# A change to a kernel

A Trainium2 kernel in Tile for eight cores. Each change is traced through the code before it is run; then its result is given, and at the end why.

## The inputs

From the reference program:

~~~python
kernel_name = 'mk_macaron_d2_jaxref_r8_9ac717'
~~~

The reference program's inputs, by name, type and shape, before any split over the cores:

~~~text
L0_attn_x: bfloat16 [1, 2048, 128]
L0_attn_Wq: bfloat16 [128, 128]
L0_attn_bq: bfloat16 [128]
L0_attn_Wk: bfloat16 [128, 128]
L0_attn_bk: bfloat16 [128]
L0_attn_Wv: bfloat16 [128, 128]
L0_attn_bv: bfloat16 [128]
L0_attn_Wo: bfloat16 [128, 128]
L0_attn_bo: bfloat16 [128]
L0_attn_qk_scale: bfloat16 [1, 1, 1, 1]
L0_ffn_gate_W: bfloat16 [8, 128]
L0_ffn_expert_W: bfloat16 [8, 128, 128]
L0_ffn_out_W: bfloat16 [128, 128]
L1_attn_Wqkv: bfloat16 [384, 128]
L1_attn_bqkv: bfloat16 [384]
L1_attn_Wout: bfloat16 [128, 128]
L1_attn_bout: bfloat16 [128]
L1_ffn_group_centroids: bfloat16 [8, 128]
L1_ffn_expert_centroids: bfloat16 [32, 128]
L1_ffn_bias: bfloat16 [32]
L1_ffn_wg: bfloat16 [32, 128, 256]
L1_ffn_wu: bfloat16 [32, 128, 256]
L1_ffn_wd: bfloat16 [32, 256, 128]
L1_ffn_sg: bfloat16 [128, 256]
L1_ffn_su: bfloat16 [128, 256]
L1_ffn_sd: bfloat16 [256, 128]
~~~

## The kernel

This version passes the check below.

~~~python
import contextlib
import ml_dtypes
import numpy as np
from concourse import bass, mybir
F32 = mybir.dt.float32
BF = mybir.dt.bfloat16
ACT = mybir.ActivationFunctionType
ALU = mybir.AluOpType
AX = mybir.AxisListType
CORES = [list(range(8))]
CAP = 320.0
SAFE = 60.0
KV = 286
NT = 4
NU = 8
def input_shard_spec():
    return {}
def _consts():
    p = np.arange(128)
    ident = np.eye(128, dtype=np.float32)
    tri = (p[:, None] < p[None, :]).astype(np.float32)
    hm = np.stack([p // 8 == j for j in (0, 1, 2, 3, 8, 9, 10, 11)] + [(p // 8) % 8 == j for j in (4, 5, 6, 7)], 1).astype(np.float32)
    cb = np.concatenate([ident, tri, np.ones((128, 128), np.float32), hm], 1)
    inv = (1.0 / 10000.0 ** (np.arange(0, 8, 2, dtype=np.float32) / np.float32(8))).astype(np.float32)
    per = np.zeros((8, 128, 32), np.float32)
    d = np.arange(8)
    sign = np.where(d < 4, -1.0, 1.0).astype(np.float32)
    for r in range(8):
        for h in range(2):
            pos = (h * 1024 + r * 128 + p).astype(np.float32)
            fr = pos[:, None] * inv[d % 4][None, :]
            per[r, :, h * 8:h * 8 + 8] = np.cos(fr)
            per[r, :, 16 + h * 8:24 + h * 8] = np.sin(fr) * sign[None, :]
    low = (np.arange(8)[None, :] < np.arange(8)[:, None]).astype(np.float32)
    low = np.repeat(low[:, None, :, None], 128, 3)
    return cb, per, low
def kernel(tc, ins, outs):
    nc = tc.nc
    V, S, G, T = nc.vector, nc.scalar, nc.gpsimd, nc.tensor
    pid = nc.sync.partition_id()
    cb_np, per_np, low_np = _consts()
    cb_d = nc.inline_tensor(cb_np.astype(ml_dtypes.bfloat16), name="cb_const")
    per_d = nc.inline_tensor(per_np, name="per_const")
    low_d = nc.inline_tensor(low_np.astype(ml_dtypes.bfloat16), name="low_const")
    with contextlib.ExitStack() as es:
        cp = es.enter_context(tc.sbuf_pool(name="cp", bufs=1))
        wk = es.enter_context(tc.sbuf_pool(name="wk", bufs=2))
        ptp = es.enter_context(tc.sbuf_pool(name="ptp", bufs=6))
        qd = es.enter_context(tc.sbuf_pool(name="qd", bufs=4))
        sp = es.enter_context(tc.psum_pool(name="sp", bufs=2))
        op = es.enter_context(tc.psum_pool(name="op", bufs=1))
        gp = es.enter_context(tc.psum_pool(name="gp", bufs=2))
        yp = es.enter_context(tc.psum_pool(name="yp", bufs=1))
        def ct(shape, dt, name):
            return cp.tile(shape, dt, name=name, tag=name)
        def wt(shape, dt, name):
            return wk.tile(shape, dt, name=name, tag=name)
        ctag = ["g"]
        act_free = [True]
        evac2 = [True]
        def pt_(shape, dt, name):
            if ctag[0] == "g":
                return gp.tile(shape, dt, name=name, tag="g")
            return sps_(shape, dt, name) if ctag[0] == "sps" else oacc_(shape, dt, name)
        def oacc_(shape, dt, name):
            t = op.tile([128, 1024 if dt == BF else 512], dt, name=name, tag="oacc")
            return view(t, shape)
        def sps_(shape, dt, name):
            t = sp.tile([128, 2048 if dt == BF else 1024], dt, name=name, tag="sps")
            return view(t, shape)
        def view(t, shape):
            n = int(np.prod(shape[1:]))
            v = t[0:shape[0], 0:n]
            if len(shape) == 3:
                v = v.rearrange("p (a b) -> p a b", b=shape[2])
            elif len(shape) == 4:
                v = v.rearrange("p (a b c) -> p a b c", b=shape[2], c=shape[3])
            elif len(shape) == 5:
                v = v.rearrange("p (a b c d) -> p a b c d", b=shape[2], c=shape[3], d=shape[4])
            return v
        xin = ct([128, 2, 128], BF, "xin")
        nc.sync.dma_start(out=xin[:], in_=ins["L0_attn_x"].rearrange("b (h r p) d -> r p (b h) d", h=2, p=128)[bass.ds(pid, 1)].rearrange("r p h d -> (r p) h d"))
        cbt = ct([128, 396], BF, "cbt")
        S.dma_start(out=cbt[:], in_=cb_d[:, :])
        identb, tri, onesb, hmaskb = cbt[:, 0:128], cbt[:, 128:256], cbt[:, 256:384], cbt[:, 384:396]
        gw = ct([8, 128], BF, "gw")
        S.dma_start(out=gw[:], in_=ins["L0_ffn_gate_W"][:, :])
        ow = ct([128, 128], BF, "ow")
        S.dma_start(out=ow[:], in_=ins["L0_ffn_out_W"][:, :])
        ew = ct([128, 2, 128], BF, "ew")
        S.dma_start(out=ew[:], in_=ins["L0_ffn_expert_W"][0:2, :, :].rearrange("e h d -> h e d"))
        wqkv0 = ct([128, 3, 128], BF, "wqkv0")
        for i, n in enumerate(["Wq", "Wk", "Wv"]):
            nc.sync.dma_start(out=wqkv0[:, i, :], in_=ins["L0_attn_" + n][:, :])
        brow0 = ct([1, 3, 128], BF, "brow0")
        for i, n in enumerate(["bq", "bk", "bv"]):
            S.dma_start(out=brow0[:, i, :], in_=ins["L0_attn_" + n].rearrange("(o n) -> o n", o=1))
        qsc = ct([1, 1], BF, "qsc")
        nc.sync.dma_start(out=qsc[:], in_=ins["L0_attn_qk_scale"].rearrange("a b c d -> (a b c) d"))
        bo_row = ct([1, 2, 128], BF, "bo_row")
        nc.sync.dma_start(out=bo_row[:, 0, :], in_=ins["L0_attn_bo"].rearrange("(o n) -> o n", o=1))
        nc.sync.dma_start(out=bo_row[:, 1, :], in_=ins["L1_attn_bout"].rearrange("(o n) -> o n", o=1))
        per = ct([128, 32], F32, "per")
        nc.sync.dma_start(out=per[:], in_=per_d[bass.ds(pid, 1), :, :].rearrange("a p f -> (a p) f"))
        low = ct([1, 8, 128], BF, "low")
        nc.sync.dma_start(out=low[:], in_=low_d[bass.ds(pid, 1)].rearrange("a o r f -> (a o) r f"))
        wo0 = ct([128, 128], BF, "wo0")
        nc.sync.dma_start(out=wo0[:], in_=ins["L0_attn_Wo"][:, :])
        cen = ct([40, 128], BF, "cen")
        nc.sync.dma_start(out=cen[0:8, :], in_=ins["L1_ffn_group_centroids"][:, :])
        nc.sync.dma_start(out=cen[8:40, :], in_=ins["L1_ffn_expert_centroids"][:, :])
        eb_row = ct([1, 32], BF, "eb_row")
        nc.sync.dma_start(out=eb_row[:], in_=ins["L1_ffn_bias"].rearrange("(o n) -> o n", o=1))
        w1 = ct([128, 3, 128], BF, "w1")
        nc.sync.dma_start(out=w1[:], in_=ins["L1_attn_Wqkv"].rearrange("(s p) i -> p s i", p=128))
        brow1 = ct([1, 3, 128], BF, "brow1")
        nc.sync.dma_start(out=brow1[:], in_=ins["L1_attn_bqkv"].rearrange("(o s n) -> o s n", o=1, s=3))
        wo1 = ct([128, 128], BF, "wo1")
        nc.sync.dma_start(out=wo1[:], in_=ins["L1_attn_Wout"][:, :])
        sgw = ct([128, 256], BF, "sgw")
        suw = ct([128, 256], BF, "suw")
        sdw = ct([128, 2, 128], BF, "sdw")
        nc.sync.dma_start(out=sgw[:], in_=ins["L1_ffn_sg"][:, :])
        nc.sync.dma_start(out=suw[:], in_=ins["L1_ffn_su"][:, :])
        nc.sync.dma_start(out=sdw[:], in_=ins["L1_ffn_sd"].rearrange("(p c) d -> p c d", c=2))
        wgt = ct([128, 32, 256], BF, "wgt")
        wut = ct([128, 32, 256], BF, "wut")
        wdt = ct([128, 32, 2, 128], BF, "wdt")
        mhalf = ct([128, 1], F32, "mhalf")
        G.memset(mhalf[:], -0.5)
        onesf = ct([1, 128], F32, "onesf")
        G.memset(onesf[:], 1.0)
        xs = [ct([128, 128], F32, "x%d" % h) for h in range(2)]
        identf = ct([128, 128], F32, "identf")
        G.tensor_copy(identf[:], identb)
        kvs = [[ct([128, KV], BF, "kv%d%d" % (l, h)) for h in range(2)] for l in range(2)]
        for l in range(2):
            for h in range(2):
                G.memset(kvs[l][h][:, 128:KV], 1.0)
        gwT = ct([128, 8], F32, "gwT")
        Amat = ct([128, 2, 128], BF, "Amat")
        w1T = ct([128, 3, 128], BF, "w1T")
        wo1T = ct([128, 128], BF, "wo1T")
        cenT = ct([128, 40], F32, "cenT")
        ebb = ct([128, 32], F32, "ebb")
        biasb = [ct([128, 128], F32, "bias%d" % l) for l in range(2)]
        qsb = ct([128, 1], F32, "qsb")
        hmask = ct([128, 12, 128], BF, "hmask")
        cntas = [[ct([1, 8, 33], BF, "cnta%d%d" % (l, h)) for h in range(2)] for l in range(2)]
        kvas = [[ct([128, 8, KV], BF, "kva%d%d" % (l, h)) for h in range(2)] for l in range(2)]
        qms = [[ct([128, 12, 128], BF, "qm%d" % h) for h in range(2)]] * 2
        def layernorm(x, need_f32, need_norm=False, tag="xtb"):
            st = wt([128, 6], F32, "st")
            mv = wt([128, 2], F32, "mv")
            V.bn_stats(st[:], x[:])
            V.bn_aggr(mv[:], st[:])
            rs = wt([128, 1], F32, "rs")
            ve = wt([128, 1], F32, "ve")
            V.tensor_scalar_add(ve[:], mv[:, 1:2], 1e-5)
            G.tensor_tensor(out=rs[:], in0=ve[:], in1=mhalf[:], op=ALU.pow)
            dt = F32 if need_f32 else BF
            xl = wt([128, 128], dt, "xl%d" % need_f32)
            V.tensor_scalar(out=xl[:], in0=x[:], scalar1=mv[:, 0:1], scalar2=rs[:], op0=ALU.subtract, op1=ALU.mult)
            ps = pt_([128, 128], dt, "lnps")
            T.transpose(ps[:], xl[:], identf[:] if need_f32 else identb)
            xtb = wt([128, 128], BF, "%s%d" % (tag, need_f32))
            xtf = rn = None
            if need_f32:
                xtf = wt([128, 128], F32, "xtf")
                V.tensor_copy(xtf[:], ps[:])
                if evac2[0]:
                    S.copy(xtb[:], ps[:])
                else:
                    V.tensor_copy(xtb[:], ps[:])
            else:
                V.tensor_copy(xtb[:], ps[:])
            if need_norm:
                n2 = wt([128, 1], F32, "n2")
                V.tensor_tensor(out=n2[:], in0=rs[:], in1=rs[:], op=ALU.mult)
                V.scalar_tensor_tensor(out=n2[:], in0=mv[:, 1:2], scalar=128.0, in1=n2[:], op0=ALU.mult, op1=ALU.mult)
                rn = wt([128, 1], F32, "rn")
                G.tensor_tensor(out=rn[:], in0=n2[:], in1=mhalf[:], op=ALU.pow)
                V.tensor_scalar_min(rn[:], rn[:], 1e12)
            return xtb, xtf, rn
        def ffn0(h, by_tanh=False):
            x = xs[h]
            xtb, xtf, _ = layernorm(x, True)
            yield
            lg = pt_([128, 8], F32, "lg")
            T.matmul(lg[:], lhsT=xtf[:], rhs=gwT[:], start=True, stop=True)
            o = pt_([128, 2, 128], F32, "ffo")
            T.matmul(o[:], lhsT=xtb[:], rhs=Amat[:], start=True, stop=True)
            mx = wt([128, 1], F32, "mx")
            V.tensor_reduce(out=mx[:], in_=lg[:], axis=AX.X, op=ALU.max, negate=True)
            ex = wt([128, 8], F32, "ex")
            sm = wt([128, 1], F32, "sm")
            if by_tanh:
                V.tensor_scalar_mul(mx[:], mx[:], 0.5)
                S.activation(ex[:], lg[:], ACT.Tanh, bias=mx[:], scale=0.5)
                den = wt([128, 8], F32, "den")
                V.tensor_scalar(out=den[:], in0=ex[:], scalar1=-1.0, scalar2=1.0, op0=ALU.mult, op1=ALU.add)
                V.reciprocal(den[:], den[:])
                V.scalar_tensor_tensor(out=ex[:], in0=ex[:], scalar=1.0, in1=den[:], op0=ALU.add, op1=ALU.mult)
                yield
                V.tensor_reduce(out=sm[:], in_=ex[:], axis=AX.X, op=ALU.add)
            else:
                S.activation(ex[:], lg[:], ACT.Exp, bias=mx[:], accum_out=sm[:])
                yield
            thr = wt([128, 1], F32, "thr")
            V.tensor_scalar_mul(thr[:], sm[:], 0.3)
            V.reciprocal(sm[:], sm[:])
            gt = wt([128, 8], F32, "gt")
            cn = wt([128, 2], F32, "cn")
            V.tensor_scalar(out=gt[:], in0=ex[:], scalar1=thr[:], scalar2=0.0, op0=ALU.is_gt, op1=ALU.add, accum_out=cn[:, 1:2])
            V.tensor_scalar(out=cn[:, 0:1], in0=cn[:, 1:2], scalar1=-1.0, scalar2=8.0, op0=ALU.mult, op1=ALU.add)
            cs = wt([128, 2], F32, "cs")
            V.scalar_tensor_tensor(out=cs[:], in0=ex[:, 0:2], scalar=sm[:], in1=cn[:], op0=ALU.mult, op1=ALU.mult)
            for e in range(2):
                V.scalar_tensor_tensor(out=x[:], in0=o[:, e, :], scalar=cs[:, e:e + 1], in1=x[:], op0=ALU.mult, op1=ALU.add)
            yield
        def qkv(l, h):
            x = xs[h]
            xtb, _, _ = layernorm(x, False)
            yield
            pq = pt_([128, 3, 128], F32, "pq")
            T.matmul(pq[:], lhsT=xtb[:], rhs=(wqkv0 if l == 0 else w1T)[:], start=True, stop=False)
            T.matmul(pq[:], lhsT=onesb[0:1, :], rhs=(brow0 if l == 0 else brow1)[:], start=False, stop=True)
            kv = kvs[l][h]
            qn = wt([128, 2, 128], BF, "qn")
            qk3 = pq[:, 0:2, :].rearrange("p s (h d) -> p (s h) d", d=8)
            qn3 = qn[:].rearrange("p s (h d) -> p (s h) d", d=8)
            if l == 0:
                sq = wt([128, 256], F32, "sq")
                S.activation(sq[:], pq[:, 0:2, :].rearrange("p s d -> p (s d)"), ACT.Square)
                nr = wt([128, 32], F32, "nr")
                V.tensor_reduce(out=nr[:], in_=sq[:].rearrange("p (h d) -> p h d", d=8), axis=AX.X, op=ALU.add)
                S.activation(nr[:], nr[:], ACT.Sqrt)
                V.tensor_scalar_add(nr[:], nr[:], 1e-6)
                V.reciprocal(nr[:], nr[:])
                V.tensor_scalar_mul(nr[:, 0:16], nr[:, 0:16], qsb[:])
                V.tensor_tensor(out=qn3, in0=qk3, in1=nr[:].unsqueeze(2).to_broadcast([128, 32, 8]), op=ALU.mult)
            else:
                t1 = wt([128, 32, 8], F32, "t1")
                V.tensor_tensor(out=t1[:], in0=qk3, in1=per[:, h * 8:h * 8 + 8].unsqueeze(1).to_broadcast([128, 32, 8]), op=ALU.mult)
                t2 = wt([128, 32, 8], F32, "t2")
                for u in range(2):
                    V.tensor_tensor(out=t2[:, :, u * 4:u * 4 + 4], in0=qk3[:, :, (1 - u) * 4:(1 - u) * 4 + 4],
                                    in1=per[:, 16 + h * 8 + u * 4:16 + h * 8 + u * 4 + 4].unsqueeze(1).to_broadcast([128, 32, 4]), op=ALU.mult)
                V.tensor_tensor(out=qn3, in0=t1[:], in1=t2[:], op=ALU.add)
            S.copy(kv[:, 128:272].rearrange("p (k c) -> p k c", c=18)[:, :, 0:16], pq[:, 2, :].rearrange("p (k c) -> p k c", c=16))
            yield
            pT = pt_([128, 2, 128], BF, "qkT")
            T.transpose(pT[:, 1, :], qn[:, 1, :], identb)
            V.tensor_copy(kv[:, 0:128], pT[:, 1, :])
            T.transpose(pT[:, 0, :], qn[:, 0, :], identb)
            qT = wt([128, 128], BF, "qT")
            V.tensor_copy(qT[:], pT[:, 0, :])
            for j in range(0, 12, 6):
                V.tensor_tensor(out=qms[l][h][:, j:j + 6, :], in0=hmask[:, j:j + 6, :], in1=qT[:].unsqueeze(1).to_broadcast([128, 6, 128]), op=ALU.mult)
            yield
            kva = kvas[l][h]
            with tc.collective(replica_groups=CORES, shared_outs=[kva[:]], sems=1) as cc:
                (recv,) = cc.sems
                cc.remote_dma_broadcast_einops(kva[:], kv[:], remote_sem=recv, repeat="R p f -> S p R f")
                cc.wait_inc(recv, 16, acquire=[kva[:]])
            if l == 1:
                V.tensor_tensor(out=x[:], in0=x[:], in1=biasb[l][:], op=ALU.add)
                yield
                q2 = wt([128, 256], F32, "q2")
                qf = qn[:].rearrange("p s d -> p (s d)")
                G.tensor_tensor(out=q2[:], in0=qf, in1=qf, op=ALU.mult)
                n8 = wt([128, 32], F32, "n8")
                V.tensor_reduce(out=n8[:], in_=q2[:].rearrange("p (h d) -> p h d", d=8), axis=AX.X, op=ALU.add)
                nx = wt([128, 1], F32, "nx")
                V.tensor_reduce(out=nx[:], in_=n8[:], axis=AX.X, op=ALU.max)
                V.tensor_scalar(out=nx[:], in0=nx[:], scalar1=float(SAFE * np.sqrt(8.0)), scalar2=None, op0=ALU.is_le)
                V.tensor_tensor(out=nx[:], in0=nx[:], in1=safe0[:], op=ALU.mult)
                V.tensor_scalar(out=risk[h][:], in0=nx[:], scalar1=-1.0, scalar2=1.0, op0=ALU.mult, op1=ALU.add)
            yield
        def row_max(l, qh):
            mm = wt([128, 16, 2], F32, "mm")
            for hd in range(16):
                hb, ip = hd // 8, (hd // 4) % 2
                rows = slice(64 * hb * ip, 64 * hb * ip + (64 if ip else 128))
                lq = qms[l][qh][rows, (8 if ip else 4 * hb) + hd % 4, :]
                for kh in range(2):
                    ps = sps_([128, 8, 128], F32, "smax")
                    for a in range(2):
                        T.matmul(ps[:, 4 * a:4 * a + 4, :], lhsT=lq, rhs=kvas[l][kh][rows, 4 * a:4 * a + 4, 0:128], start=True, stop=True)
                    V.tensor_reduce(out=mm[:, hd, kh:kh + 1], in_=ps[:].rearrange("p a b -> p (a b)"), axis=AX.X, op=ALU.max)
            nmx = wt([128, 16], F32, "nmx")
            V.tensor_reduce(out=nmx[:], in_=mm[:], axis=AX.X, op=ALU.max, negate=True)
            hi = wt([128, 16], BF, "nhi")
            V.tensor_copy(hi[:], nmx[:])
            V.tensor_tensor(out=nmx[:], in0=nmx[:], in1=hi[:], op=ALU.subtract)
            dg = wt([128, 512], BF, "dg")
            V.memset(dg[:], 0.0)
            V.tensor_copy(dg[:, 0:496:33], hi[:])
            V.tensor_copy(dg[:, 16:512:33], nmx[:])
            rows = wt([128, 32, 128], BF, "ye")[0:32, 0:16, :]
            for hd in range(16):
                pm = pt_([32, 128], BF, "pm")
                T.transpose(pm[:], dg[:, hd * 32:hd * 32 + 32], identb)
                V.tensor_copy(rows[:, hd, :], pm[:])
            return rows
        last_av = []
        oaccs = {}
        lastpt = []
        def attn(l, qh, kh, wide):
            scale = 1.0 if l == 0 else float(1.0 / np.sqrt(np.float32(8)))
            if kh == 0:
                oaccs[l, qh] = oacc_([128, 512], F32, "oacc%d%d" % (l, qh))
            oacc = oaccs[l, qh]
            pts = {}
            mrows = row_max(l, qh) if guard[0] else None
            def av(r):
                for jp, i in ([(jp, i) for jp in range(2) for i in (1, 3, 0, 2)] if wide else
                              [(jp, 2 * i2 + i) for i2 in range(2) for jp in range(2) for i in range(2)]):
                        T.matmul(
                            oacc[32 * i:32 * i + 32, jp * 256:(jp + 1) * 256],
                            lhsT=kvas[l][kh][:, r, 128 + 18 * (2 * i + jp):160 + 18 * (2 * i + jp)],
                            rhs=pts[r, i % 2][:, i // 2, jp * 256:(jp + 1) * 256],
                            start=(kh == 0 and r == 0 and jp == 0), stop=(kh == 1 and r == 7),
                            skip_group_check=True,
                        )
            for r in range(8):
                first = (l, qh, kh, r) == (1, 0, 1, 0)
                with tc.manual_schedule(engines={mybir.EngineType.PE}) if first else contextlib.nullcontext():
                  for ip in range(2):
                      st = sps_([128, 2, 512], F32, "st")
                      for a in range(2):
                          T.matmul(
                              st[:, a, :],
                              lhsT=kvas[l][kh][64 * a * ip:64 * a * ip + (64 if ip else 128), r, 0:128],
                              rhs=qms[l][qh][64 * a * ip:64 * a * ip + (64 if ip else 128), 8 if ip else 4 * a:12 if ip else 4 * a + 4, :],
                              start=True, stop=not guard[0],
                          )
                          if guard[0]:
                              T.matmul(st[:, a, :], lhsT=onesb[0:32, :], rhs=mrows[:, 8 * a + 4 * ip:8 * a + 4 * ip + 4, :], start=False, stop=True)
                      pt = ptp.tile([128, 2, 512], BF, name="pt", tag="pt")
                      S.activation(pt[:], st[:], ACT.Exp, scale=scale)
                      pts[r, ip] = pt
                      lastpt[:] = [pt]
                      if ip == 1 and r > 0:
                          av(r - 1)
                      elif ip == 1 and kh == 1:
                          last_av.pop()()
                      if not first:
                          yield
            if kh == 0:
                last_av.append(lambda: av(7))
            else:
                av(7)
        def post(l, h):
            x = xs[h]
            osb = wt([128, 2, 2, 128], F32, "osb")
            of = osb[:].rearrange("p a b c -> p (a b c)")
            V.tensor_copy(of[:], oaccs[l, h][:])
            yield
            ot = (pt_ if ctag[0] == "g" else sps_)([128, 2, 2, 4, 32], F32, "ot")
            for jp in range(2):
                for hf in range(2):
                    T.transpose(ot[:, jp, hf, :, :], osb[:, jp, hf, :], identf[:])
            rc = wt([128, 2, 2, 4], F32, "rc")
            V.reciprocal(rc[:], ot[:, :, :, :, 16])
            at = wt([128, 128], BF, "at")
            av = at[:].rearrange("p (i j f d) -> p f j i d", i=4, j=2, f=2, d=8)
            for hf in range(2):
                V.tensor_tensor(
                    out=av[:, hf], in0=ot[:, :, hf, :, hf * 8:hf * 8 + 8],
                    in1=rc[:, :, hf, :].unsqueeze(3).to_broadcast([128, 2, 4, 8]), op=ALU.mult)
            yield
            pT = pt_([128, 128], BF, "atT_")
            T.transpose(pT[:], at[:], identb)
            atT = wt([128, 128], BF, "atT")
            V.tensor_copy(atT[:], pT[:])
            po = pt_([128, 128], F32, "po")
            T.matmul(po[:], lhsT=atT[:], rhs=(wo0 if l == 0 else wo1T)[:], start=True, stop=True)
            V.tensor_tensor(out=x[:], in0=po[:], in1=x[:], op=ALU.add)
            yield
        lnd, gates, outs_e, combined = {}, {}, {}, {}
        guard = [False]
        risk = [ct([128, 1], F32, "risk%d" % h) for h in range(2)]
        safe0 = ct([128, 1], F32, "safe0")
        for h in range(2):
            G.memset(risk[h][:], 0.0)
        def router(l, h):
            x = xs[h]
            xtb, xtf, rn = layernorm(x, True, True, "xr")
            lnd[l, h] = xtb
            yield
            raw = pt_([128, 40], F32, "raw")
            T.matmul(raw[:], lhsT=xtf[:], rhs=cenT[:], start=True, stop=True)
            g8 = wt([128, 8], F32, "g8")
            V.max(out=g8[:], in_=raw[:, 0:8])
            ms = wt([128, 32], F32, "ms")
            V.scalar_tensor_tensor(out=ms[:], in0=raw[:, 8:40], scalar=rn[:], in1=ebb[:], op0=ALU.mult, op1=ALU.add)
            pen = wt([128, 8], F32, "pen")
            V.tensor_scalar(out=pen[:], in0=raw[:, 0:8], scalar1=g8[:, 3:4], scalar2=-1.0, op0=ALU.is_ge, op1=ALU.add)
            msv = ms[:].rearrange("p (g k) -> p g k", k=4)
            V.scalar_tensor_tensor(out=msv, in0=pen[:].unsqueeze(2).to_broadcast([128, 8, 4]), scalar=1e9, in1=msv, op0=ALU.mult, op1=ALU.add)
            yield
            e8 = wt([128, 8], F32, "e8")
            V.max(out=e8[:], in_=ms[:])
            M = wt([128, 33], BF, "M")
            V.tensor_copy(M[:, 32:33], risk[h][:])
            V.tensor_scalar(out=M[:, 0:32], in0=ms[:], scalar1=e8[:, 3:4], scalar2=None, op0=ALU.is_ge)
            pc = pt_([1, 33], F32, "pc")
            T.matmul(pc[:], lhsT=onesb[:, 0:1], rhs=M[:], start=True, stop=True)
            cnt = wt([1, 33], BF, "cnt")
            V.tensor_copy(cnt[:], pc[:])
            cnta = cntas[l][h]
            with tc.collective(replica_groups=CORES, shared_outs=[cnta[:]], sems=1) as cc:
                (recv,) = cc.sems
                cc.remote_dma_broadcast_einops(cnta[:], cnt[:], remote_sem=recv, repeat="R p f -> S p R f")
                cc.wait_inc(recv, 16, acquire=[cnta[:]])
            yield
            nm = wt([128, 1], F32, "nm")
            V.tensor_scalar_mul(nm[:], e8[:, 0:1], -0.5)
            tt = wt([128, 32], F32, "tt")
            S.activation(tt[:], ms[:], ACT.Tanh, bias=nm[:], scale=0.5)
            td = wt([128, 32], F32, "td")
            V.tensor_scalar(out=td[:], in0=tt[:], scalar1=-1.0, scalar2=1.0, op0=ALU.mult, op1=ALU.add)
            V.reciprocal(td[:], td[:])
            gx = wt([128, 32], F32, "gx")
            V.scalar_tensor_tensor(out=gx[:], in0=tt[:], scalar=1.0, in1=td[:], op0=ALU.add, op1=ALU.mult)
            sm = wt([128, 1], F32, "gsm")
            V.tensor_tensor(out=gx[:], in0=gx[:], in1=M[:, 0:32], op=ALU.mult)
            V.tensor_reduce(out=sm[:], in_=gx[:], axis=AX.X, op=ALU.add)
            V.reciprocal(sm[:], sm[:])
            V.tensor_scalar_mul(gx[:], gx[:], sm[:])
            yield
            pos = pt_([128, 32], F32, "pos")
            T.matmul(pos[:], lhsT=tri, rhs=M[:, 0:32], start=True, stop=False)
            if h == 1:
                for r in range(8):
                    T.matmul(pos[:], lhsT=onesb[0:1, :], rhs=cntas[l][0][:, r, 0:32], start=False, stop=False)
            for r in range(8):
                T.matmul(pos[:], lhsT=low[:, r, :], rhs=cnta[:, r, 0:32], start=False, stop=(r == 7))
            gk = wt([128, 32], F32, "gk")
            V.scalar_tensor_tensor(out=gk[:], in0=pos[:], scalar=CAP, in1=gx[:], op0=ALU.is_lt, op1=ALU.mult)
            dg = ct([128, 32, 128], BF, "dgk")
            for e in range(0, 32, 4):
                G.tensor_tensor(out=dg[:, e:e + 4, :], in0=identb.unsqueeze(1).to_broadcast([128, 4, 128]),
                                in1=gk[:, e:e + 4].unsqueeze(2).to_broadcast([128, 4, 128]), op=ALU.mult)
            gates[l, h] = dg
            yield
        def wg_(e):
            return (sgw[:, :] if e < 0 else wgt[:, e, :]).rearrange("d (p c) -> d c p", c=2)
        def wu_(e):
            return (suw[:, :] if e < 0 else wut[:, e, :]).rearrange("d (p c) -> d c p", c=2)
        moes = {}
        def moe(l, h, ntanh):
            while (l, h) not in lnd:
                yield
            xtb = lnd[l, h]
            ye = wt([128, 32, 128], BF, "ye")
            hsh = wt([128, 1, 2, 128], BF, "hsh")
            pend = []
            cur = [None]
            def flush(keep):
                while len(pend) > keep:
                    e, hs = pend.pop(0)
                    if e % 4 == 0:
                        cur[0] = yp.tile([128, 4, 128], F32, name="yq", tag="yT")
                    for c in range(2):
                        T.matmul(cur[0][:, e % 4, :], lhsT=hs[:, c, :], rhs=wdt[:, e, c, :], start=(c == 0), stop=(c == 1))
                    if e % 4 == 3:
                        (S.copy if act_free[0] and (e < 24 or l == 1 or h == 0) else V.tensor_copy)(ye[:, e - 3:e + 1, :], cur[0][:])
            def upart(es, a_, half):
                n = len(es)
                if not half and 2 * ntanh <= es[0] < 2 * (ntanh + nu):
                    u = up[:, es[0] - 2 * ntanh:es[0] - 2 * ntanh + n]
                else:
                    u = gp.tile([128, 2, 2, 128], F32, name="u", tag="g")
                    for k, e in enumerate(es):
                        for c in range(2):
                            T.matmul(u[:, k, c, :], lhsT=wu_(e)[:, c, :], rhs=xtb[:], start=True, stop=True)
                hs = hsh if es[0] < 0 else ptp.tile([128, 2, 2, 128], BF, name="hs", tag="hs")
                if half:
                    V.scalar_tensor_tensor(out=hs[:, 0:n], in0=a_, scalar=0.5, in1=u[:, 0:n], op0=ALU.mult, op1=ALU.mult)
                else:
                    if False:
                        us = qd.tile([128, 2, 2, 128], BF, name="us", tag="th")
                        S.copy(us[:, 0:n], u[:, 0:n])
                        u = us
                    V.tensor_tensor(out=hs[:, 0:n], in0=a_, in1=u[:, 0:n], op=ALU.mult)
                if es[0] >= 0:
                    for k, e in enumerate(es):
                        pend.append((e, hs[:, k]))
            for p in range(ntanh):
                es = [2 * p, 2 * p + 1]
                g = gp.tile([128, 2, 2, 128], F32, name="g", tag="g")
                for k, e in enumerate(es):
                    for c in range(2):
                        T.matmul(g[:, k, c, :], lhsT=wg_(e)[:, c, :], rhs=xtb[:], start=True, stop=True)
                th = qd.tile([128, 2, 2, 128], BF, name="th", tag="th")
                S.activation(th[:], g[:], ACT.Tanh, scale=0.5)
                a_ = qd.tile([128, 2, 2, 128], BF, name="a_", tag="a_")
                V.scalar_tensor_tensor(out=a_[:], in0=th[:], scalar=1.0, in1=g[:], op0=ALU.add, op1=ALU.mult)
                upart(es, a_[:], True)
                flush(2)
                yield
            moes[l, h] = True
            yield
            up, nu = None, 0
            if h == 0:
                nu = NU
                up = ct([128, 2 * NU, 2, 128], BF, "up")
                for p in range(nu):
                    u = gp.tile([128, 2, 2, 128], F32, name="u", tag="g")
                    for k in range(2):
                        for c in range(2):
                            T.matmul(u[:, k, c, :], lhsT=wu_(2 * (p + ntanh) + k)[:, c, :], rhs=xtb[:], start=True, stop=True)
                    V.tensor_copy(up[:, 2 * p:2 * p + 2], u[:])
                    yield
                moes[l, h, 1] = True
                yield
            rest = list(range(2 * ntanh, 32))
            quads = [rest[i:i + 4] for i in range(0, len(rest), 4)] + [[-1]]
            sgs = {}
            zb = []
            def hold():
                if not zb:
                    z = wt([128, 1], F32, "zb")
                    V.tensor_scalar(out=z[:], in0=lastpt[0][:, 0, 0:1], scalar1=0.0, scalar2=0.0, op0=ALU.is_lt, op1=ALU.mult)
                    zb.append(z)
                return zb[0][:]
            def gpart(q):
                es = quads[q]
                n = len(es)
                g = sps_([128, 4, 2, 128], F32, "gq")
                for k, e in enumerate(es):
                    for c in range(2):
                        T.matmul(g[:, k, c, :], lhsT=wg_(e)[:, c, :], rhs=xtb[:], start=True, stop=True)
                sg = ptp.tile([128, 4, 2, 128], BF, name="sg", tag="sg")
                S.activation(sg[:, 0:n], g[:, 0:n], ACT.Silu, bias=hold())
                sgs[q] = sg
            LA = 2
            for q in range(min(LA, len(quads))):
                gpart(q)
                yield
            for q in range(len(quads)):
                for k in range(0, len(quads[q]), 2):
                    es = quads[q][k:k + 2]
                    upart(es, sgs[q][:, k:k + len(es)], False)
                    flush(2)
                    yield
                if q + LA < len(quads):
                    gpart(q + LA)
            flush(0)
            outs_e[l, h] = (ye, hsh)
            yield
        def combine(l, h):
            while (l, h) not in gates or (l, h) not in outs_e:
                yield
            x = xs[h]
            ye, hsh = outs_e[l, h]
            dg = gates[l, h]
            ya = oacc_([128, 4, 128], F32, "ya") if h == 1 else yp.tile([128, 4, 128], F32, name="ya", tag="yT")
            for c in range(2):
                T.matmul(ya[:, 0, :], lhsT=hsh[:, 0, c, :], rhs=sdw[:, c, :], start=(c == 0), stop=False)
            for e in range(32):
                T.matmul(ya[:, 0, :], lhsT=dg[:, e, :], rhs=ye[:, e, :], start=False, stop=(e == 31))
            V.scalar_tensor_tensor(out=x[:] if l == 0 else obs[h][:], in0=ya[:, 0, :], scalar=0.5, in1=x[:], op0=ALU.mult, op1=ALU.add)
            combined[l, h] = True
            yield
        obs = [ct([128, 128], BF, "ob%d" % h) for h in range(2)]
        oalls = [ct([128, 8, 128], BF, "oall%d" % h) for h in range(2)]
        def out_half(h):
            ob = obs[h]
            oall = oalls[h]
            with tc.collective(replica_groups=CORES, shared_outs=[oall[:]], sems=1) as cc:
                (recv,) = cc.sems
                cc.remote_dma_broadcast_einops(oall[:], ob[:], remote_sem=recv, repeat="R p f -> S p R f")
                cc.wait_inc(recv, 16, acquire=[oall[:]])
            nc.sync.dma_start(
                out=outs[0][0, h * 1024:(h + 1) * 1024, :].rearrange("(r p) d -> p r d", p=128), in_=oall[:])
            yield
        def prep0():
            pw = pt_([128, 128], BF, "pw")
            T.transpose(pw[:], ow[:], identb)
            owT = wt([128, 128], BF, "owT")
            V.tensor_copy(owT[:], pw[:])
            pw = pt_([128, 8], BF, "pwg")
            T.transpose(pw[:], gw[:], identb[0:8, 0:8])
            V.tensor_copy(gwT[:], pw[:])
            pA = pt_([128, 2, 128], F32, "pA")
            for e in range(2):
                T.matmul(pA[:, e, :], lhsT=ew[:, e, :], rhs=owT[:], start=True, stop=True)
            S.mul(Amat[:], pA[:], 0.5)
        def prep_qs():
            G.tensor_copy(hmask[:], hmaskb.unsqueeze(2).to_broadcast([128, 12, 128]))
            qsf = wt([1, 1], F32, "qsf")
            V.tensor_copy(qsf[:], qsc[:])
            pqs = pt_([128, 1], F32, "pqs")
            T.matmul(pqs[:], lhsT=onesf[0:1, :], rhs=qsf[:], start=True, stop=True)
            V.tensor_copy(qsb[:], pqs[:])
            lo_ = wt([128, 1], F32, "qslo")
            V.tensor_scalar(out=safe0[:], in0=qsb[:], scalar1=SAFE, scalar2=None, op0=ALU.is_le)
            V.tensor_scalar(out=lo_[:], in0=qsb[:], scalar1=-SAFE, scalar2=None, op0=ALU.is_ge)
            V.tensor_tensor(out=safe0[:], in0=safe0[:], in1=lo_[:], op=ALU.mult)
        def bias_prep(l):
            pbb = pt_([128, 128], F32, "pbb")
            T.matmul(pbb[:], lhsT=onesb[0:1, :], rhs=bo_row[:, l, :], start=True, stop=True)
            V.tensor_copy(biasb[l][:], pbb[:])
        def bias_add():
            for h in range(2):
                V.tensor_tensor(out=xs[h][:], in0=xs[h][:], in1=biasb[0][:], op=ALU.add)
            yield
        def prep1():
            z = wt([128, 1], F32, "z1")
            V.tensor_scalar(out=z[:], in0=lastpt[0][:, 0, 0:1], scalar1=0.0, scalar2=0.0, op0=ALU.is_lt, op1=ALU.mult)
            identz = wt([128, 128], BF, "identz")
            V.tensor_scalar_add(identz[:], identb, z[:])
            cf_ = wt([40, 128], F32, "cenf")
            V.tensor_scalar_add(cf_[:], cen[:], z[0:40, :])
            cs_ = wt([40, 128], F32, "cens")
            V.tensor_tensor(out=cs_[:], in0=cf_[:], in1=cf_[:], op=ALU.mult)
            cn_ = wt([40, 1], F32, "cenn")
            V.tensor_reduce(out=cn_[:], in_=cs_[:], axis=AX.X, op=ALU.add)
            G.tensor_tensor(out=cn_[:], in0=cn_[:], in1=mhalf[0:40, 0:1], op=ALU.pow)
            V.tensor_scalar_min(cn_[:], cn_[:], 1e12)
            V.tensor_scalar_mul(cf_[:], cf_[:], cn_[:])
            yield
            pw1 = pt_([128, 3, 128], BF, "pw1")
            for i in range(3):
                T.transpose(pw1[:, i, :], w1[:, i, :], identz[:])
            V.tensor_copy(w1T[:], pw1[:])
            yield
            pw = pt_([128, 128], BF, "pw2")
            T.transpose(pw[:], wo1[:], identz[:])
            V.tensor_copy(wo1T[:], pw[:])
            yield
            bias_prep(1)
            yield
            bias_prep(0)
            yield from bias_add()
            peb = pt_([128, 32], F32, "peb")
            T.matmul(peb[:], lhsT=onesb[0:1, :], rhs=eb_row[:], start=True, stop=True)
            V.tensor_copy(ebb[:], peb[:])
            yield
            yield
            pcn = pt_([128, 40], F32, "pcn")
            T.transpose(pcn[:], cf_[:], identf[0:40, 0:40])
            V.tensor_copy(cenT[:], pcn[:])
            yield
        def run(*gens):
            live = list(gens)
            while live:
                for g in list(live):
                    try:
                        next(g)
                    except StopIteration:
                        live.remove(g)
        def chain(*gens):
            for g in gens:
                yield from g
        def merge(main, side, ratio, lead=0):
            acc = 0.0
            for _ in range(lead):
                next(side, None)
            for _ in main:
                acc += ratio
                while acc >= 1.0:
                    acc -= 1.0
                    next(side, None)
            for _ in side:
                pass
        def until(gen, cond):
            for _ in gen:
                if cond():
                    return
                yield
        def tagged(gen, tag):
            while True:
                ctag[0] = tag
                try:
                    next(gen)
                except StopIteration:
                    ctag[0] = "g"
                    return
                ctag[0] = "g"
                yield
        def warm(rhs, n):
            d = yp.tile([128, 4, 128], F32, name="warm", tag="yT")
            for _ in range(n):
                T.matmul(d[:], lhsT=identb, rhs=rhs, start=True, stop=True)
        def urgent(gen):
            while True:
                with contextlib.nullcontext():
                    try:
                        next(gen)
                    except StopIteration:
                        return
                yield
        def load_experts():
            for w in (wgt, wut, wdt):
                V.tensor_copy(w[0:1, :, 0:1].rearrange("p (a b) c -> p a (b c)", a=4)[:, :, 0:1] if w is not wdt else w[0:1, :, 0, 0:1].rearrange("p (a b) c -> p a (b c)", a=4)[:, :, 0:1],
                              kvas[0][1][0:1, 0:4, 0:1])
            for q in range(4):
                e = slice(q * 8, q * 8 + 8)
                nc.sync.dma_start(out=wgt[:, e, :], in_=ins["L1_ffn_wg"][e].rearrange("e d h -> d e h"))
                nc.sync.dma_start(out=wut[:, e, :], in_=ins["L1_ffn_wu"][e].rearrange("e d h -> d e h"))
                nc.sync.dma_start(out=wdt[:, e, :, :], in_=ins["L1_ffn_wd"][e].rearrange("e (p c) d -> p e c d", c=2))
            yield
        def program():
            for st in (oaccs, lnd, gates, outs_e, combined, moes):
                st.clear()
            act_free[0] = evac2[0] = True
            ctag[0] = "g"
            for h in range(2):
                V.tensor_copy(xs[h][:], xin[:, h, :])
            run(ffn0(0), tagged(ffn0(1), "sps"))
            pre = wt([128, 1], F32, "pre")
            S.activation(pre[:], xs[1][:, 0:1], ACT.Square)
            S.activation(pre[:], pre[:], ACT.Sqrt)
            if not guard[0]:
                prep_qs()
            run(qkv(0, 0), tagged(qkv(0, 1), "sps"))
            act_free[0] = False
            evac2[0] = False
            merge(chain(attn(0, 0, 0, True), attn(0, 0, 1, True)), chain(iter([None] * 6), *([bias_add()] if guard[0] else [prep1(), load_experts()])), 0.5)
            mA = []
            def par(*gens):
                live = list(gens)
                while live:
                    for g in list(live):
                        try:
                            next(g)
                        except StopIteration:
                            live.remove(g)
                    yield
            def sideA(l, pre, nt):
                yield from pre
                m = moe(l, 0, nt)
                mA.append(m)
                yield from par(router(l, 0), until(m, lambda: (l, 0) in moes))
            merge(attn(0, 1, 0, True), sideA(0, chain(post(0, 0), ffn0(0)), NT), 1.2)
            with contextlib.nullcontext():
                merge(attn(0, 1, 1, True), until(mA[0], lambda: (0, 0, 1) in moes), 0.5)
            act_free[0] = True
            warm(lastpt[0][:, 0, :], 6)
            def chainB():
                yield from post(0, 1)
                yield from ffn0(1, True)
                r = router(0, 1)
                for _ in range(4):
                    next(r)
                    yield
                while (0, 0) not in combined:
                    yield
                yield from qkv(1, 0)
                yield from r
            run(urgent(tagged(chainB(), "oacc")), chain(mA.pop(), combine(0, 0), moe(0, 1, 0), combine(0, 1)))
            act_free[0] = False
            merge(attn(1, 0, 0, True), qkv(1, 1), 0.5)
            for _ in attn(1, 0, 1, True):
                pass
            merge(attn(1, 1, 0, True), sideA(1, post(1, 0), NT), 1.2)
            with contextlib.nullcontext():
                merge(attn(1, 1, 1, True), until(mA[0], lambda: (1, 0, 1) in moes), 0.5)
            act_free[0] = True
            warm(lastpt[0][:, 0, :], 6)
            run(urgent(tagged(chain(post(1, 1), router(1, 1)), "oacc")), chain(mA.pop(), combine(1, 0), par(out_half(0), moe(1, 1, 0)), combine(1, 1), out_half(1)))
        prep0()
        program()
        fl = wt([1, 2, 8], F32, "fl")
        for h in range(2):
            V.tensor_copy(fl[:, h, :], cntas[1][h][:, :, 32])
        fs = wt([1, 1], F32, "fs")
        V.tensor_reduce(out=fs[:], in_=fl[:].rearrange("p a b -> p (a b)"), axis=AX.X, op=ALU.add)
        fi = wt([1, 1], mybir.dt.int32, "fi")
        V.tensor_copy(fi[:], fs[:])
        rv = nc.values_load(fi[0:1, 0:1], min_val=0, max_val=2048)
        with tc.If(rv > 0):
            guard[0] = True
            program()
~~~

## The check

Each version is built for the chip and then run in the instruction-level simulator with its race detector on. The run must end, and the outputs must be finite and agree with the reference within bounds. A version can fail by a data race, a semaphore race, a deadlock, NaN or inf, wrong values, a read of memory that it has not written, or a refusal by the build. The simulator fills memory that was never written with NaN and refuses most reads of bytes that still belong to an earlier tile. Tile gives a tile its slot at its first write; tiles of one tag take their slots in the order in which the code first writes them, while other ready work may be reordered; a deadlock over slots is found when the kernel is built.

## Change 1, to the kernel above

~~~diff
--- before.py
+++ after.py
@@ -551,17 +551,19 @@
             flush(0)
             outs_e[l, h] = (ye, hsh)
             yield
-        def combine(l, h):
+        def combine(l, h, parts=0):
             while (l, h) not in gates or (l, h) not in outs_e:
                 yield
             x = xs[h]
             ye, hsh = outs_e[l, h]
             dg = gates[l, h]
-            ya = oacc_([128, 4, 128], F32, "ya") if h == 1 else yp.tile([128, 4, 128], F32, name="ya", tag="yT")
+            ya = oacc_([128, 4, 128], F32, "ya") if (l, h) == (1, 1) else yp.tile([128, 4, 128], F32, name="ya", tag="yT")
             for c in range(2):
                 T.matmul(ya[:, 0, :], lhsT=hsh[:, 0, c, :], rhs=sdw[:, c, :], start=(c == 0), stop=False)
             for e in range(32):
                 T.matmul(ya[:, 0, :], lhsT=dg[:, e, :], rhs=ye[:, e, :], start=False, stop=(e == 31))
+                if parts and e % parts == parts - 1 and e < 31:
+                    yield
             V.scalar_tensor_tensor(out=x[:] if l == 0 else obs[h][:], in0=ya[:, 0, :], scalar=0.5, in1=x[:], op0=ALU.mult, op1=ALU.add)
             combined[l, h] = True
             yield
@@ -752,9 +754,17 @@
                     yield
                 yield from qkv(1, 0)
                 yield from r
-            run(urgent(tagged(chainB(), "oacc")), chain(mA.pop(), combine(0, 0), moe(0, 1, 0), combine(0, 1)))
+            run(urgent(tagged(chainB(), "oacc")), chain(mA.pop(), combine(0, 0), moe(0, 1, 0)))
             act_free[0] = False
-            merge(attn(1, 0, 0, True), qkv(1, 1), 0.5)
+            kA = attn(1, 0, 0, True)
+            cB = combine(0, 1, 8)
+            with tc.manual_schedule(engines={mybir.EngineType.PE}):
+                for _ in range(5):
+                    next(kA)
+                    next(cB, None)
+                for _ in cB:
+                    pass
+            merge(kA, qkv(1, 1), 2.0)
             for _ in attn(1, 0, 1, True):
                 pass
             merge(attn(1, 1, 0, True), sideA(1, post(1, 0), NT), 1.2)
~~~

### Trace

1. Hunk list.
 - `combine(l, h, parts=0)`: new argument.
 - `ya` takes tag `oacc` only for (1,1). So (0,1) moves to tag `yT` of pool `yp` (one slot, one bank).
 - A `yield` after every `parts`-th matmul of the 32, except the last.
 - `combine(0, 1)` leaves the `run(...)` chain of the layer-0 MoE.
 - `kA = attn(1, 0, 0, True)` and `cB = combine(0, 1, 8)` are stepped five times under `tc.manual_schedule` on the PE, and `cB` is then drained.
 - `merge(kA, qkv(1, 1), 2.0)` replaces the merge at 0.5.

2. PSUM space. `sps` holds 1024 fp32 per partition, 4 KiB, in 2 slots: 4 banks. `oacc` is 1 bank, `g` 2 banks, `yT` 1 bank. The total is 8 banks, and no tile grows. `ya` as [128, 4, 128] fp32 is 2 KiB, exactly the `yT` slot, and `combine(0, 0)` already uses that form.

3. Hand run of the five trips.
 - `kA` trip 1: r=0, ip=0, `st` and `pt`. `cB` trip 1: two `hsh` matmuls (c=0 with `start`), then e=0..7; 7 % 8 == 7 yields.
 - Trip 2: r=0, ip=1 (r is 0 and kh is 0, so no `av`), then e=8..15.
 - Trip 3: r=1, ip=0, then e=16..23.
 - Trip 4: r=1, ip=1 and `av(0)`, then e=24..31. e=31 has `stop`, and `e < 31` bars a yield there; the `scalar_tensor_tensor` follows, then `combined`, then the final yield.
 - Trip 5: r=2, ip=0; `next(cB, None)` meets the end. The drain loop does nothing.
 All 34 matmuls of the group are emitted once, with one `start` and one `stop`.

4. Does `combine` spin on its `while` line? `gates[0, 1]` is set in `router(0, 1)`, which `chainB` finishes by `yield from r`. `outs_e[0, 1]` is set at the end of `moe(0, 1, 0)`. `run` returns only when both generators are exhausted, so both keys exist and the `while` exits on its first test.

5. Is the partial sum in `ya` disturbed by the matmuls between its parts? The Trainium skill's PSUM page says a `first_mm` clears bits over the bank it writes, on the quadrants it writes. The intervening writers are `st` (bank pair of `sps`) and `av(0)` (bank of `oacc`, with its own `start` at r=0, jp=0). Neither is the `yT` bank, and two live tiles do not share a bank. With no `moe` or `warm` in the five trips, nothing else takes `yT`. The four parts therefore sum as before.

6. Slot of `yT`. The preceding tile is `cur[0]` for e=28..31 in `moe(0, 1, 0)`; its last reader is the copy into `ye[:, 28:32, :]`, emitted before `ya`. `ya` is released by the `scalar_tensor_tensor`. The next `yT` tile is in `moe(1, 0, NT)`, long after. One slot suffices in program order.

7. Slot of `oacc`. Earlier the (0,1) `ya` stood between `chainB`'s tiles and `oaccs[1, 0]`; now it is gone. `chainB`'s last `oacc` tile is `pos`, read by `V.scalar_tensor_tensor(out=gk[:], ...)`. `oaccs[1, 0]` is first written in trip 4 by `av(0)`, and `pt_` outside `tagged` has `ctag` "g", so `qkv(1, 1)` takes `g` slots. No tile of `oacc` is needed while `oaccs[1, 0]` lives.

8. Could the forced PE order contradict slots, giving a deadlock? In trips 1 to 5 `sps` goes through five `st` tiles with two slots. Each is freed by its own `Exp`, which depends on no later PE instruction. Five `pt` tiles need at most five of six slots; the pts of `attn(0, 1, 1)` have their last readers in its `av(7)`, in `warm`, and in `hold()`, all earlier in program order. The matmuls of `combine` wait for `ye`, `hsh` and `dg`, produced by earlier instructions. Every wait points backwards in the order that is forced, so no cycle is seen. How the builder treats instructions outside the block is not printed; the same construct already wraps `attn(1, 0, 1)` at r=0.

9. The guarded copy: `row_max` takes a `ye` slot for `rows` in trip 1, while `ye` of (0,1) is still unread. Does the two-slot tag run out? Order of first writes near here: rows of `attn(0, 1, 1)`, `ye` of (0,1), rows of `attn(1, 0, 0)`. The `ye` of (0,0) died in `combine(0, 0)`, and the rows of `attn(0, 1, 1)` with its last score matmul. Two live tiles, two slots. The rows of `attn(1, 0, 1)` come after `combine(0, 1)` has read its `ye`. Inside `row_max` the 32 `smax` tiles each go free at a `tensor_reduce`, and the 16 `pm` at a copy, so the PE order holds here too.

10. `dgk` has one slot. The (0,1) tile is read until trip 4; the next is written in `router(1, 0)`, under `attn(1, 1, 0)`. `hsh` has two slots and the next user is `moe(1, 0)`. Both stay valid across the delay.

11. Who reads `xs[1]`? `combine(0, 1)` writes it in trip 4; its next reader is the `layernorm` of `qkv(1, 1)`, traced in the later merge. Tracing in that order gives the read-after-write dependency. `attn(1, 0, 0)` reads only `qms[1][0]` and `kvas[1][0]`, from `qkv(1, 0)`, which `chainB` completed. `qms` is shared by the layers, but `attn(0, 1, 1)` ended before `qkv(1, 1)` writes `qms[1][1]`.

12. Merge counts. `kA` yields 16 times; 5 are gone and 11 remain, giving up to 22 steps of `qkv(1, 1)`, which yields about five times. Any remainder would be drained by `for _ in side`. `kvas[1][1]` is therefore traced before `attn(1, 0, 1)`. At its end `kA` appends `av(7)`, popped at r=0 of kh=1, as before. The collective's order relative to the other collectives is unchanged: `kv` of (1,1) still follows `cnt` of (0,1).

13. Row tiles: at ip=1 the two 64-row matmuls write `st[:, 0, :]` and `st[:, 1, :]`, separate banks. The neighbouring full-row matmuls of `combine` write `yT`. No bank is shared by different row tiles.

14. Weighing. The riskiest new access is the accumulation of `ya` in `yT`, split over four trips inside a forced PE order. It is closed by `yT` having no other writer in that span and by every producer being traced earlier. What remains open is the unprinted behaviour of the manual block. The forecast is a pass.

Verdict before the run: it passes the check (chance of passing: 86 in 100).

### Result

The version passed the check.

## Why change 1 passed

A near version deadlocked:

~~~text
concourse.bass_interp.DeadlockException: Deadlock detected!
Tile oacc10_2004 (needed by I-2052, InstMatmult from kernel.py::319) is waiting for a slot of tag 'oacc' of pool 'op' (bufs=1); all of that tag's slots are held by ya_2010.
If the tiles on a line above must be live at the same time, raise bufs= for their tag or give some of them another tag.
Core 0, ins I-2053, InstMatmult from kernel.py::319 deadlocked waiting for instruction I-2052, InstMatmult from kernel.py::319 to start in instruction I-2053
Core 0, ins I-2054, InstMatmult from kernel.py::319 deadlocked waiting for instruction I-2052, InstMatmult from kernel.py::319 to start in instruction I-2054
[cut]
~~~

From that version to this one:

~~~diff
--- before.py
+++ after.py
@@ -558,5 +558,5 @@
             ye, hsh = outs_e[l, h]
             dg = gates[l, h]
-            ya = oacc_([128, 4, 128], F32, "ya") if h == 1 else yp.tile([128, 4, 128], F32, name="ya", tag="yT")
+            ya = oacc_([128, 4, 128], F32, "ya") if (l, h) == (1, 1) else yp.tile([128, 4, 128], F32, name="ya", tag="yT")
             for c in range(2):
                 T.matmul(ya[:, 0, :], lhsT=hsh[:, 0, c, :], rhs=sdw[:, c, :], start=(c == 0), stop=False)
~~~

The place that could break is the single slot of tag `oacc` while `kA` and `cB` alternate under `tc.manual_schedule(engines={mybir.EngineType.PE})`. `oaccs[1, 0]` is created in trip 1, but its first write is `av(0)` in trip 4. `ya` of (0,1) is first written in trip 1, by the `hsh` matmuls.

In the near version the condition `h == 1` gave `ya` the tag `oacc`. It then held the one slot (`bufs=1`) until the `scalar_tensor_tensor` after e=31. In trip 4 `next(kA)` emits `av(0)` before `next(cB, None)` emits e=24..31. With the PE order fixed, `av(0)` waits for the slot and the matmuls that would free it stand behind `av(0)`. The message names this: `oacc10_2004` waits and the slot is "held by ya_2010". I-2052 is likely the first matmul of `av(0)`; the cut message does not show the tail.

Here `(l, h) == (1, 1)` sends `ya` to `yT`, which has no other writer in the five trips, so `av(0)` finds `oacc` free. In the kernel before the change `ya` could use `oacc` because `combine(0, 1)` was traced in full before `attn(1, 0, 0)`.

The deciding rule, that a slot is taken at the first write, is the stated Tile rule; the message agrees with it.

The trace in hindsight. The forecast was right. Steps 7 and 8 decided it: step 7 found that `ya` of (0,1) no longer stands on `oacc` and that `oaccs[1, 0]` is first written in trip 4; step 8 found that no slot wait points forward in the forced PE order. Neither spelled out the cycle that the old condition would have made, and step 14 ranked the split accumulation as riskier.

Two steps are false for the guarded copy, though neither bears on the verdict. Step 11 says that `attn(1, 0, 0)` reads only `qms[1][0]` and `kvas[1][0]`; with `guard[0]` set, `row_max(1, 0)` also reads `kvas[1][1]`, ahead of the `qkv(1, 1)` of that pass, as it did before the change. Step 13 says that no bank is shared by different row tiles; with `guard[0]` set, at ip=1 the matmul of `onesb[0:32, :]` adds from rows 0 to 31 into `st[:, 1, :]`, the bank that the matmul on rows 64 to 127 has just written, in lines that the change leaves alone. The other steps hold. Recounted: 8 banks, 34 matmuls, 16 yields of `kA` with 11 left, 5 yields of `qkv(1, 1)`, 32 `smax` and 16 `pm` tiles.

Steps 8 and 14 left the unprinted behaviour of the manual block open. The pass shows only that it did no harm to this version in the simulator; a chip was not run.

To carry over. When two generators are interleaved under a forced PE order, list the first write and the last reader of every tile on a one-slot tag. A tile whose remaining matmuls come, in that PE order, after a matmul that first writes another tile on that tag deadlocks.
